# A change to a kernel

A Trainium2 kernel in Tile for eight cores. Each change is traced through the code before it is run; then its result is given, and at the end why.

## The inputs

From the reference program:

~~~python
kernel_name = 'mk_perceiver_d1_seqx_r4_3a2d67'
~~~

The reference program's inputs, by name, type and shape, before any split over the cores:

~~~text
x: bfloat16 [64, 64, 256]
ctx_1024: bfloat16 [64, 256, 256]
L0_xattn_Wq: bfloat16 [256, 256]
L0_xattn_bq: bfloat16 [256]
L0_xattn_Wk: bfloat16 [256, 256]
L0_xattn_bk: bfloat16 [256]
L0_xattn_Wv: bfloat16 [256, 256]
L0_xattn_bv: bfloat16 [256]
L0_xattn_Wo: bfloat16 [256, 256]
L0_xattn_bo: bfloat16 [256]
L0_attn_w_qkv: bfloat16 [256, 768]
L0_attn_b_qkv: bfloat16 [768]
L0_attn_w_out: bfloat16 [256, 256]
L0_attn_b_out: bfloat16 [256]
L0_ffn_w_gate: bfloat16 [1024, 256]
L0_ffn_w_up: bfloat16 [1024, 256]
L0_ffn_w_down: bfloat16 [256, 1024]
~~~

## The kernel

This version passes the check below.

~~~python
from contextlib import ExitStack
from concourse import mybir, bass
import concourse.tile as tile
from concourse.masks import make_identity
BF = mybir.dt.bfloat16
F16 = mybir.dt.float16
F32 = mybir.dt.float32
AF = mybir.ActivationFunctionType
OP = mybir.AluOpType
AX = mybir.AxisListType
PSUM = bass.MemoryType.PSUM
MAGIC = 1536.0
NEG = -1.0e38
EPS = 1e-5
CORES = [list(range(8))]
WARM = 8
DEFAULT = {"obv": "D", "fyc": "D", "fmx": "D", "h": "D", "fs": "D", "qd": "D", "kT": "D", "va": "A", "ox": "D", "yT": "D", "lnev": "D", "sqd": "D", "skd": "D", "svd": "A", "o2": "D", "wabs": "A", "wev": "D", "hi": "D"}
ORDER = """
dcon pcon warm dcon2 lnst0 lnst1 bipe lnrs0 pk01 bidv pk00 lnrs1 kT01 bip kT00@A lnxn0 pv00 bid lnxn1 lnpt0 va00
lnpt1 pv01 lnev0@A lnev1 wg1o pk11 va01 pv10 kT11 wabs q10 pv11 va10@D pk21 qd10 va11 pk20 kT21@A q00 kT20@A q11
qd00 pv30 qd11@A pk31 obv0 va30 s000 kT31@A s001 q01 e000 pv21 obv1@Q qd01 e001 s011 va21@D wps pk10 e011 wpt
s010 wg1 kT10 s201 e010 po00 obp0 e201 s101 obr0 wg1w po01 wg2o e101 xb3 wtern s100 xb0 s111 e100 pk30 xb1 nx0
pv20 e111 xb2 kT30 s110 va20 s211 e110 tx0 po10 ox0 e211 s300 po11 e300 s310 nx1 s200 e310 tx1 pw0 ox1 wtp e200
x10 pw1 st0 s311 x11 po20 e311 st1 s301 wev s210 ve0 wg2 e301 rs0 obp1 pv31 obr1 e210 po30 xn0 x1b0 va31 po21
x1b1 po31 nx2 nx3 tx2 pt0 ox2 tx3 pw2 yT0 ox3@A sk01 x12 sk00 st2 skd01@A x1b2 sq01 sq00 skd00 sqd01@A sv01
sqd00 pw3 svd01 sv00 x13 wg2w zs00 open svd00 st3 x1b3 ve1 rs1 zs01 ze00 xn1 ze01 pt1 p20 yT1 sk11 n20 sv10
skd11@A sq10 sv11 svd10 sqd10 p21 svd11 sk10 n21 t20 sq11 skd10 o20@A t21 sqd11@A o21 w20 w21 x20 zs11 x21 fst1
zs10 fyc1 frs1 ze11 fst0 fya1 frs0 ze10 fsc1 fmx1 fyc0@A p23 fyi1 fya0 p22 n23 fpt1 n22 t23 o23@A fyT1 t22 fsc0
w23 o22@A gu11 x23 fmx0@Q fyi0 fst3 fpt0 w22 sg11 gu10 fyT0 frs3 x22 fyc3 fst2 fya3 up11 frs2 fsc3 fyc2@A gu01
h11@Q fyi3 sg10 fya2 up10 fsc2 fpt3 fmx3@Q sg01 gu00 fyT3 fmx2@Q fyi2 up01 h10 am11 h01@Q gu30 sg00 am10 up00
fm1 fpt2 sg30 gu31 h00@Q fyT2 up30 hi1 am01 gu20 fs1@Q sg31 h30@Q am00 up31 ph1 fm0 sg20 gu21 h31@Q up20 hi0 hT1
ph0 am30 sg21 fs0@Q py1 h20@Q up21 hT0 am31 py0 h21@Q fin1 fm3 snd1 fin0 fs3@Q hi3@A am21 snd0 out1 am20 ph3 fm2
hi2 fs2@Q hT3 ph2 py3 hT2 py2 fin3 snd3 out0 fin2 snd2 out3 out2
"""
def input_shard_spec():
    a = ("core_a", "core_b", "hbm")
    return {
        "x": (a, None, None),
        "ctx_1024": (a, None, None),
        "L0_ffn_w_gate": (a, None),
        "L0_ffn_w_up": (a, None),
        "L0_ffn_w_down": (None, a),
    }
def kernel(tc, ins, outs):
    nc = tc.nc
    with (
        tc.tile_pool(name="cst", bufs=1) as cst,
        tc.tile_pool(name="big", bufs=1) as big,
        tc.tile_pool(name="wk", bufs=1) as wk,
        tc.tile_pool(name="psS", bufs=2, space=PSUM) as psS,
        tc.tile_pool(name="psM", bufs=4, space=PSUM) as psM,
    ):
        nc.scalar.preload_act_table_set("exp_and_others")
        x_sb = cst.tile([128, 4, 256], BF, name="x_sb")
        cT = cst.tile([128, 2, 2048], BF, name="cT")
        wT = cst.tile([128, 4, 2, 256], BF, name="wT")
        wqkv = cst.tile([128, 2, 768], BF, name="wqkv")
        wout = cst.tile([128, 2, 256], BF, name="wout")
        brow = cst.tile([4, 128], BF, name="brow")
        brow2 = cst.tile([8, 128], BF, name="brow2")
        bo_b = cst.tile([128, 2, 256], BF, name="bo_b")
        wgu = cst.tile([128, 2, 256], BF, name="wgu")
        wdn = cst.tile([128, 2, 128], BF, name="wdn")
        def rows(ap):
            return ap.rearrange("(c p) f -> p c f", p=128)
        cv = ins["ctx_1024"][:, :, :].rearrange("b t f -> (b t) f")
        xv = rows(ins["x"][:, :, :].rearrange("b t f -> (b t) f"))
        ld = nc.sync.dma_start
        def ldw(i):
            n = ["Wq", "Wk", "Wv", "Wo"][i]
            nc.sync.dma_start_transpose(out=wT[:, i], in_=ins["L0_xattn_" + n][:, :])
        def ldc(g):
            nc.sync.dma_start_transpose(out=cT[:, :, 512 * g : 512 * g + 512], in_=cv[512 * g : 512 * g + 512, :])
        lda = nc.scalar.dma_start
        ld(out=x_sb[:, 0:2], in_=xv[:, 0:2])
        def ldb(dst, n):
            lda(out=dst, in_=ins[n][:].rearrange("(c p) -> c p", p=128))
        ldb(brow[0:2, :], "L0_xattn_bq")
        ldb(brow[2:4, :], "L0_xattn_bk")
        lda(out=x_sb[:, 2:4], in_=xv[:, 2:4])
        ldb(brow2[0:2, :], "L0_xattn_bv")
        ldb(brow2[2:8, :], "L0_attn_b_qkv")
        ldw(1)
        ldc(0)
        ldw(0)
        ldw(2)
        ldc(1)
        ldc(2)
        ldw(3)
        ldc(3)
        lda(out=wgu[:, 0], in_=ins["L0_ffn_w_gate"][:, :])
        lda(out=wgu[:, 1], in_=ins["L0_ffn_w_up"][:, :])
        lda(out=wdn[:], in_=rows(ins["L0_ffn_w_down"][:, :]))
        for i, n in enumerate(["L0_xattn_bo", "L0_attn_b_out"]):
            ld(out=bo_b[:, i], in_=ins[n][:].unsqueeze(0).to_broadcast([128, 256]))
        ld(out=wqkv[:], in_=rows(ins["L0_attn_w_qkv"][:, :]))
        ld(out=wout[:], in_=rows(ins["L0_attn_w_out"][:, :]))
        mhalf = cst.tile([128, 4], F32, name="mhalf")
        nc.vector.memset(mhalf[:], -0.5)
        junk_in = cst.tile([128, 512], BF, name="junk_in")
        nc.vector.memset(junk_in[:], 1.0)
        wsum = cst.tile([128, 4], F32, name="wsum")
        nc.vector.memset(wsum[:], 0.0)
        ident = cst.tile([128, 128], BF, name="ident")
        make_identity(nc, ident[:])
        ones = cst.tile([128, 128], F32, name="ones")
        magic = cst.tile([128, 1], F32, name="magic")
        ident16 = cst.tile([128, 128], F16, name="ident16")
        mask8 = cst.tile([128, 8], F32, name="mask8")
        mask2 = cst.tile([128, 2], F32, name="mask2")
        vaug = big.tile([128, 16, 16, 17], BF, name="vaug")
        vaug2 = big.tile([128, 4, 16, 2, 17], BF, name="vaug2")
        cneg = cst.tile([128, 8, 64], BF, name="cneg")
        bias = cst.tile([128, 12], F32, name="bias")
        bmask = cst.tile([128, 4, 2], F32, name="bmask")
        orow = cst.tile([128, 2, 256], F32, name="orow")
        BQ, BK, BV, BQ2, BK2, BV2 = 0, 2, 4, 6, 8, 10
        xnT = big.tile([128, 2, 512], BF, name="xnT")
        qbd = big.tile([128, 2, 2, 512], BF, name="qbd")
        kT = big.tile([128, 2, 2048], BF, name="kT")
        rec_all = big.tile([128, 16, 8], F32, name="rec_all")
        xb = big.tile([128, 4, 256], F32, name="xb")
        x1 = big.tile([128, 4, 256], F32, name="x1")
        x1b = big.tile([128, 4, 256], F32, name="x1b")
        x2 = big.tile([128, 4, 256], F32, name="x2")
        mine = big.tile([128, 4, 256], BF, name="mine")
        wmean = cst.tile([128, 4], F32, name="wmean")
        wall = big.tile([128, 8, 6, 128], BF, name="wall")
        wparts = cst.tile([128, 8, 4], F32, name="wparts")
        wv3 = [wgu[:, 0], wgu[:, 1], wdn[:].rearrange("p c f -> p (c f)")]
        ov = outs[0][:, :, :].rearrange("b t f -> (b t) f").rearrange("(r c p) f -> c p r f", p=128, c=4)
        ops, T = {}, {}
        def op(*names):
            def deco(fn):
                for n in names:
                    key, idx = n if isinstance(n, tuple) else (n, ())
                    ops[key + "".join(map(str, idx))] = (fn, idx)
                return fn
            return deco
        def each(key, *dims):
            out = [()]
            for d in dims:
                out = [o + (k,) for o in out for k in range(d)]
            return [(key, o) for o in out]
        def psum(shape, key, dt=F32):
            T[key] = psM.tile(shape, dt, name="m" + key, tag="m")
            return T[key]
        def copy(eng, out, in_):
            if eng == "A":
                nc.scalar.copy(out, in_)
            else:
                nc.vector.tensor_copy(out, in_)
        def add_bias(eng, out, in_, col):
            if eng == "A":
                nc.scalar.activation(out, in_, AF.Identity, bias=bias[:, col : col + 1])
            else:
                nc.vector.tensor_scalar(out, in_, bias[:, col : col + 1], None, op0=OP.add)
        def q_blocks(eng, dst, src, col):
            for h in range(2):
                if eng == "A":
                    c = col if col < 2 else col - 4
                    nc.scalar.activation(
                        dst[:, h], src, AF.Identity, bias=bmask[:, c, h : h + 1], scale=mask2[:, h : h + 1]
                    )
                else:
                    nc.vector.tensor_scalar(
                        dst[:, h], src, bias[:, col : col + 1], mask2[:, h : h + 1], op0=OP.add, op1=OP.mult
                    )
        def wtile(shape, key, dt=BF, **kw):
            T[key] = wk.tile(shape, dt, name=key, **kw)
            return T[key]
        @op("dcon")
        def _(e):
            nc.vector.tensor_reduce(mask8[:], ident[:].rearrange("p (h e) -> p h e", e=16), axis=AX.X, op=OP.add)
            nc.vector.tensor_reduce(mask2[:], mask8[:].rearrange("p (j h) -> p h j", h=2), axis=AX.X, op=OP.add)
        @op("dcon2")
        def _(e):
            nc.vector.memset(ones[:], 1.0)
            nc.vector.memset(magic[:], MAGIC)
            nc.vector.tensor_copy(ident16[:], ident[:])
            nc.vector.memset(vaug[:, :, :, 16:17], 1.0)
        @op("pcon")
        def _(e):
            nc.gpsimd.memset(vaug2[:], 0.0)
            for b in range(2):
                nc.gpsimd.memset(vaug2[64 * b : 64 * b + 64, :, :, b, 16:17], 1.0)
            nc.gpsimd.memset(cneg[:], 0.0)
            for b in range(2):
                nc.gpsimd.affine_select(
                    out=cneg[64 * b : 64 * b + 64],
                    in_=cneg[64 * b : 64 * b + 64],
                    compare_op=OP.is_ge,
                    fill=NEG,
                    base=0,
                    pattern=[[0, 8], [1, 64]],
                    channel_multiplier=-1,
                )
        @op("warm")
        def _(e):
            junk_ps = psS.tile([128, 512], F32, name="junk_ps", tag="S")
            for _ in range(WARM):
                nc.tensor.matmul(junk_ps[:], ident[:], junk_in[:], start=True, stop=True)
        @op(*each("lnst", 2))
        def _(e, h):
            st, mv = wtile([128, 2, 6], f"lst{h}", F32), wtile([128, 2, 2], f"lmv{h}", F32)
            for i in range(2):
                nc.vector.bn_stats(st[:, i], x_sb[:, 2 * h + i])
            for i in range(2):
                nc.vector.bn_aggr(mv[:, i], st[:, i])
            nc.vector.tensor_scalar(wtile([128, 2], f"lve{h}", F32)[:], mv[:, :, 1], EPS, None, op0=OP.add)
        @op(*each("lnrs", 2))
        def _(e, h):
            nc.gpsimd.tensor_tensor(wtile([128, 2], f"lrs{h}", F32)[:], T[f"lve{h}"][:], mhalf[:, 0:2], op=OP.pow)
        def normal(dst, src, mv, rs):
            nc.vector.tensor_scalar(dst, src, mv, rs, op0=OP.subtract, op1=OP.mult)
        @op(*each("lnxn", 2))
        def _(e, h):
            xn = wtile([128, 2, 256], f"lxn{h}")
            for i in range(2):
                normal(xn[:, i], x_sb[:, 2 * h + i], T[f"lmv{h}"][:, i, 0:1], T[f"lrs{h}"][:, i : i + 1])
        @op(*each("lnpt", 2))
        def _(e, h):
            pt = psum([128, 2, 256], f"lpt{h}", BF)
            for i in range(2):
                for c in range(2):
                    nc.tensor.transpose(
                        pt[:, c, i * 128 : i * 128 + 128], T[f"lxn{h}"][:, i, c * 128 : c * 128 + 128], ident[:]
                    )
        @op(*each("lnev", 2))
        def _(e, h):
            copy(e, xnT[:, :, h * 256 : h * 256 + 256], T[f"lpt{h}"][:])
            if h == 1:
                nc.vector.tensor_scalar(wparts[:, 0], xnT[:, 0, 256:260], 0.0, None, op0=OP.mult)
        @op("bipe")
        def _(e):
            nc.tensor.transpose(psum([128, 4], "bi", BF)[:], brow[:], ident[0:4, 0:4])
        def masked_bias(i, c):
            nc.vector.tensor_tensor(
                bmask[:, 2 * i : 2 * i + 2],
                bias[:, c : c + 2].unsqueeze(2).to_broadcast([128, 2, 2]),
                mask2[:].unsqueeze(1).to_broadcast([128, 2, 2]),
                op=OP.mult,
            )
        @op("bidv")
        def _(e):
            nc.vector.tensor_copy(bias[:, 0:4], T["bi"][:])
            masked_bias(0, BQ)
        @op("bip")
        def _(e):
            nc.tensor.transpose(psum([128, 8], "bi2", BF)[:], brow2[:], ident[0:8, 0:8])
        @op("bid")
        def _(e):
            nc.vector.tensor_copy(bias[:, 4:12], T["bi2"][:])
            masked_bias(1, BQ2)
        @op(*each("obv", 2))
        def _(e, i):
            bv_b = wtile([128, 2, 128], f"bvb{i}")
            for hg in range(2):
                c = (BV, BV2)[i] + hg
                if e == "Q":
                    nc.gpsimd.tensor_scalar(bv_b[:, hg], ones[:], bias[:, c : c + 1], 1.0, op0=OP.mult, op1=OP.mult)
                else:
                    nc.vector.tensor_scalar(bv_b[:, hg], ones[:], bias[:, c : c + 1], None, op0=OP.mult)
        @op(*each("obp", 2))
        def _(e, i):
            pr = psum([128, 256], f"obp{i}")
            W = (wT[:, 3], wout)[i]
            for hg in range(2):
                nc.tensor.matmul(pr[:], T[f"bvb{i}"][:, hg], W[:, hg], start=hg == 0, stop=hg == 1)
        @op(*each("obr", 2))
        def _(e, i):
            nc.vector.tensor_tensor(orow[:, i], T[f"obp{i}"][:], bo_b[:, i], op=OP.add)
        @op(*each("xb", 4))
        def _(e, g):
            nc.gpsimd.tensor_tensor(xb[:, g], x_sb[:, g], orow[:, 0], op=OP.add)
        @op(*each("q", 2, 2))
        def _(e, hg, h):
            pq = psum([128, 256], f"q{hg}{h}")
            for ic in range(2):
                nc.tensor.matmul(
                    pq[:],
                    wT[:, 0, ic, hg * 128 : hg * 128 + 128],
                    xnT[:, ic, h * 256 : h * 256 + 256],
                    start=ic == 0,
                    stop=ic == 1,
                )
        @op(*each("qd", 2, 2))
        def _(e, hg, h):
            q_blocks(e, qbd[:, hg, :, h * 256 : h * 256 + 256], T[f"q{hg}{h}"][:], BQ + hg)
        @op(*each("pk", 4, 2))
        def _(e, g, hg):
            pk = psum([128, 512], f"pk{g}{hg}")
            for ic in range(2):
                nc.tensor.matmul(
                    pk[:],
                    wT[:, 1, ic, hg * 128 : hg * 128 + 128],
                    cT[:, ic, g * 512 : g * 512 + 512],
                    start=ic == 0,
                    stop=ic == 1,
                )
        @op(*each("kT", 4, 2))
        def _(e, g, hg):
            add_bias(e, kT[:, hg, g * 512 : g * 512 + 512], T[f"pk{g}{hg}"][:], BK + hg)
        @op(*each("pv", 4, 2))
        def _(e, g, b):
            pv = psum([128, 2, 256], f"pv{g}{b}")
            for kc in range(2):
                for ic in range(2):
                    c = 4 * g + 2 * b + kc
                    nc.tensor.matmul(
                        pv[:, kc], cT[:, ic, c * 128 : c * 128 + 128], wT[:, 2, ic], start=ic == 0, stop=ic == 1
                    )
        @op(*each("va", 4, 2))
        def _(e, g, b):
            c0 = 4 * g + 2 * b
            copy(e, vaug[:, c0 : c0 + 2, :, 0:16], T[f"pv{g}{b}"][:].rearrange("p k (h e) -> p k h e", e=16))
        @op(*each("s", 4, 2, 2))
        def _(e, g, b, jp):
            bb = 2 * g + b
            s = T[f"s{g}{b}{jp}"] = psS.tile([128, 2, 2, 2, 2, 64], F32, name="s", tag="S")
            for kc in range(2):
                for hg in range(2):
                    for jj in range(2):
                        r = 64 * jp + 32 * jj
                        nc.tensor.matmul(
                            s[:, jj, kc, hg],
                            kT[r : r + 32, hg, bb * 256 + kc * 128 : bb * 256 + kc * 128 + 128],
                            qbd[r : r + 32, hg, :, bb * 64 : bb * 64 + 64],
                            start=True,
                            stop=True,
                            tile_position=(r, 0),
                        )
        @op(*each("e", 4, 2, 2))
        def _(e, g, b, jp):
            ex = wtile([128, 2, 2, 2, 2, 64], f"e{g}{b}{jp}")
            nc.scalar.activation(ex[:], T[f"s{g}{b}{jp}"][:], AF.Exp, scale=0.25)
        @op(*each("po", 4, 2))
        def _(e, g, b):
            if b == 0:
                psum([128, 2, 8, 17], f"po{g}")
            for i in range(8):
                for hg in range(2):
                    for kc in range(2):
                        nc.tensor.matmul(
                            T[f"po{g}"][64 * hg : 64 * hg + 64, b, i],
                            T[f"e{g}{b}{i // 4}"][:, (i // 2) % 2, kc, hg, i % 2],
                            vaug[:, 4 * g + 2 * b + kc, 8 * hg + i],
                            start=kc == 0,
                            stop=kc == 1,
                        )
        def normalize(v, slot, key):
            on = wtile([128, 2, 8, 16], key)
            nc.vector.reciprocal(rec_all[:, slot : slot + 2], v[:, :, :, 16])
            nc.vector.tensor_tensor(
                on[:],
                v[:, :, :, 0:16],
                rec_all[:, slot : slot + 2].unsqueeze(3).to_broadcast([128, 2, 8, 16]),
                op=OP.mult,
            )
        def out_T(key, on):
            pt = psum([128, 2, 128], key, BF)
            for b in range(2):
                nc.tensor.transpose(pt[:, b], on[:, b].rearrange("p i e -> p (i e)"), ident[:])
        def out_T2(e, key, pt):
            oT = wtile([128, 2, 128], key)
            copy(e, oT[:].rearrange("p h (b q) -> p h b q", b=2), pt[:].rearrange("p b (h q) -> p h b q", h=2))
        def out_proj(key, oT, W):
            pw = psum([128, 256], key)
            for hg in range(2):
                nc.tensor.matmul(pw[:], oT[:, hg], W[:, hg], start=hg == 0, stop=hg == 1)
        @op(*each("nx", 4))
        def _(e, g):
            normalize(T[f"po{g}"][:], 2 * g, f"on{g}")
        @op(*each("tx", 4))
        def _(e, g):
            out_T(f"tx{g}", T[f"on{g}"])
        @op(*each("ox", 4))
        def _(e, g):
            out_T2(e, f"oT{g}", T[f"tx{g}"])
        @op(*each("pw", 4))
        def _(e, g):
            out_proj(f"pw{g}", T[f"oT{g}"], wT[:, 3])
        @op(*each("x1", 4))
        def _(e, g):
            nc.vector.tensor_tensor(x1[:, g], T[f"pw{g}"][:], xb[:, g], op=OP.add)
        @op(*each("x1b", 4))
        def _(e, g):
            nc.gpsimd.tensor_tensor(x1b[:, g], x1[:, g], orow[:, 1], op=OP.add)
        @op(*each("st", 4))
        def _(e, g):
            if f"bst{g // 2}" not in T:
                wtile([128, 2, 6], f"bst{g // 2}", F32)
                wtile([128, 2, 2], f"bmv{g // 2}", F32)
            st, mv = T[f"bst{g // 2}"], T[f"bmv{g // 2}"]
            nc.vector.bn_stats(st[:, g % 2], x1[:, g])
            nc.vector.bn_aggr(mv[:, g % 2], st[:, g % 2])
        @op(*each("ve", 2))
        def _(e, f):
            nc.vector.tensor_scalar(wtile([128, 2], f"bve{f}", F32)[:], T[f"bmv{f}"][:, :, 1], EPS, None, op0=OP.add)
        @op(*each("rs", 2))
        def _(e, f):
            nc.gpsimd.tensor_tensor(wtile([128, 2], f"brs{f}", F32)[:], T[f"bve{f}"][:], mhalf[:, 0:2], op=OP.pow)
        @op(*each("xn", 2))
        def _(e, f):
            xn = wtile([128, 2, 256], f"xn{f}")
            for i in range(2):
                normal(xn[:, i], x1[:, 2 * f + i], T[f"bmv{f}"][:, i, 0:1], T[f"brs{f}"][:, i : i + 1])
        @op(*each("pt", 2))
        def _(e, f):
            pt = psum([128, 2, 256], f"pt{f}", BF)
            for i in range(2):
                for c in range(2):
                    nc.tensor.transpose(
                        pt[:, c, i * 128 : i * 128 + 128], T[f"xn{f}"][:, i, c * 128 : c * 128 + 128], ident[:]
                    )
        @op(*each("yT", 2))
        def _(e, f):
            copy(e, wtile([128, 2, 256], f"yT{f}")[:], T[f"pt{f}"][:])
        def proj(key, f, c):
            p = psum([128, 256], key)
            for ic in range(2):
                nc.tensor.matmul(
                    p[:], wqkv[:, ic, c * 128 : c * 128 + 128], T[f"yT{f}"][:, ic], start=ic == 0, stop=ic == 1
                )
        @op(*each("sq", 2, 2))
        def _(e, f, hg):
            proj(f"sq{f}{hg}", f, hg)
        @op(*each("sk", 2, 2))
        def _(e, f, hg):
            proj(f"sk{f}{hg}", f, 2 + hg)
        @op(*each("sqd", 2, 2))
        def _(e, f, hg):
            q_blocks(e, wtile([128, 2, 256], f"qb{f}{hg}")[:], T[f"sq{f}{hg}"][:], BQ2 + hg)
        @op(*each("skd", 2, 2))
        def _(e, f, hg):
            add_bias(e, wtile([128, 256], f"k2{f}{hg}")[:], T[f"sk{f}{hg}"][:], BK2 + hg)
        @op(*each("sv", 2, 2))
        def _(e, f, g):
            pv = psum([128, 256], f"sv{f}{g}")
            for ic in range(2):
                nc.tensor.matmul(
                    pv[:],
                    T[f"yT{f}"][:, ic, g * 128 : g * 128 + 128],
                    wqkv[:, ic, 512:768],
                    start=ic == 0,
                    stop=ic == 1,
                )
        @op(*each("svd", 2, 2))
        def _(e, f, g):
            for b in range(2):
                r = slice(64 * b, 64 * b + 64)
                copy(e, vaug2[r, 2 * f + g, :, b, 0:16], T[f"sv{f}{g}"][r].rearrange("p (h e) -> p h e", e=16))
        @op(*each("zs", 2, 2))
        def _(e, f, jp):
            s = T[f"zs{f}{jp}"] = psS.tile([128, 2, 2, 2, 2, 64], F32, name="zs", tag="S")
            for jj in range(2):
                nc.tensor.matmul(
                    s[:, jj].rearrange("p g a h q -> p (g a h q)"),
                    ident[:],
                    cneg[:].rearrange("p h q -> p (h q)"),
                    start=True,
                    stop=False,
                    skip_group_check=True,
                )
            for g in range(2):
                for hg in range(2):
                    for b in range(2):
                        t0 = g * 128 + b * 64
                        for jj in range(2):
                            r = 64 * jp + 32 * jj
                            nc.tensor.matmul(
                                s[64 * b : 64 * b + 64, jj, g, hg],
                                T[f"k2{f}{hg}"][r : r + 32, t0 : t0 + 64],
                                T[f"qb{f}{hg}"][r : r + 32, :, t0 : t0 + 64],
                                start=False,
                                stop=True,
                                skip_group_check=True,
                                tile_position=(r, 64 * b),
                            )
        @op(*each("ze", 2, 2))
        def _(e, f, jp):
            ex = wtile([128, 2, 2, 2, 2, 64], f"ze{f}{jp}")
            nc.scalar.activation(ex[:], T[f"zs{f}{jp}"][:], AF.Exp, scale=0.25)
        @op(*each("p2", 4))
        def _(e, t):
            po = psum([128, 8, 2, 17], f"p2{t}")
            for i in range(8):
                for hg in range(2):
                    nc.tensor.matmul(
                        po[64 * hg : 64 * hg + 64, i],
                        T[f"ze{t // 2}{i // 4}"][:, (i // 2) % 2, t % 2, hg, i % 2],
                        vaug2[:, t, 8 * hg + i],
                        start=True,
                        stop=True,
                    )
        @op(*each("n2", 4))
        def _(e, t):
            normalize(T[f"p2{t}"][:].rearrange("p i b e -> p b i e"), 8 + 2 * t, f"on2{t}")
        @op(*each("t2", 4))
        def _(e, t):
            out_T(f"t2{t}", T[f"on2{t}"])
        @op(*each("o2", 4))
        def _(e, t):
            out_T2(e, f"oT2{t}", T[f"t2{t}"])
        @op(*each("w2", 4))
        def _(e, t):
            out_proj(f"w2{t}", T[f"oT2{t}"], wout)
        @op(*each("x2", 4))
        def _(e, t):
            nc.vector.tensor_tensor(x2[:, t], T[f"w2{t}"][:], x1b[:, t], op=OP.add)
        @op("wabs")
        def _(e):
            for i, v in enumerate(wv3):
                if e == "A":
                    junk = wtile([128, 256], f"junk{i}")
                    nc.scalar.activation(junk[:], v, AF.Abs, accum_out=wsum[:, i : i + 1])
                else:
                    nc.vector.tensor_reduce(
                        wsum[:, i : i + 1], v, axis=AX.X, op=OP.add, apply_absolute_value=True
                    )
        @op("wps")
        def _(e):
            nc.tensor.matmul(psum([128, 4], "wps")[:], ones[:], wsum[:], start=True, stop=True)
        @op("wpt")
        def _(e):
            nc.vector.tensor_copy(wtile([128, 4], "wpart", F32)[:], T["wps"][:])
        stack = ExitStack()
        held = {}
        def open_cc(outs_, n):
            held["cc"] = stack.enter_context(tc.collective(replica_groups=CORES, shared_outs=outs_, sems=n))
        @op("wg1o")
        def _(e):
            open_cc([wparts[:]], 1)
        @op("wg1")
        def _(e):
            cc = held["cc"]
            held["inc"] = cc.remote_dma_broadcast_einops(
                wparts[:], T["wpart"][:], remote_sem=cc.sems[0], repeat="R p c -> S p R c"
            )
        @op("wg1w")
        def _(e):
            held["cc"].wait_inc(held["cc"].sems[0], held["inc"], acquire=[wparts[:]])
            stack.close()
        @op("wtern")
        def _(e):
            winv = wtile([128, 4], "winv", F32)
            nc.vector.tensor_reduce(wmean[:], wparts[:].rearrange("p r c -> p c r"), axis=AX.X, op=OP.add)
            nc.vector.tensor_scalar(wmean[:], wmean[:], 1.0 / 262144.0, EPS, op0=OP.mult, op1=OP.max)
            nc.vector.reciprocal(winv[:], wmean[:])
            tern, tpos, tneg = (wtile([128, 6, 128], k) for k in ("tern", "tpos", "tneg"))
            for i, v in enumerate(wv3):
                for t, thr, cmp in ((tpos, 0.5, OP.is_gt), (tneg, -0.5, OP.is_lt)):
                    nc.vector.tensor_scalar(
                        t[:, 2 * i : 2 * i + 2].rearrange("p c f -> p (c f)"),
                        v,
                        winv[:, i : i + 1],
                        thr,
                        op0=OP.mult,
                        op1=cmp,
                    )
            nc.vector.tensor_tensor(tern[:], tpos[:], tneg[:], op=OP.subtract)
        @op("wtp")
        def _(e):
            pt6 = psum([128, 6, 128], "wtp", BF)
            for k in range(6):
                nc.tensor.transpose(pt6[:, k], T["tern"][:, k], ident[:])
        @op("wev")
        def _(e):
            copy(e, wtile([128, 6, 128], "wmine")[:], T["wtp"][:])
        @op("wg2o")
        def _(e):
            open_cc([wall[:]], 1)
        @op("wg2")
        def _(e):
            cc = held["cc"]
            held["inc"] = cc.remote_dma_broadcast_einops(
                wall[:], T["wmine"][:], remote_sem=cc.sems[0], repeat="R p k c -> S p R k c"
            )
        @op("wg2w")
        def _(e):
            held["cc"].wait_inc(held["cc"].sems[0], held["inc"], acquire=[wall[:]])
            stack.close()
        @op(*each("fst", 4))
        def _(e, t):
            st, mv, ve = (wtile([128, k], f"c{n}{t}", F32) for n, k in (("st", 6), ("mv", 2), ("ve", 1)))
            wtile([128, 10], f"mx{t}", F32)
            nc.vector.bn_stats(st[:], x2[:, t])
            nc.vector.bn_aggr(mv[:], st[:])
            nc.vector.tensor_scalar(ve[:], mv[:, 1:2], EPS, None, op0=OP.add)
        @op(*each("frs", 4))
        def _(e, t):
            nc.gpsimd.tensor_tensor(wtile([128, 1], f"crs{t}", F32)[:], T[f"cve{t}"][:], mhalf[:, 0:1], op=OP.pow)
        @op(*each("fyc", 4))
        def _(e, t):
            yc = wtile([128, 256], f"yc{t}", F32)
            if e == "A":
                nc.scalar.activation(yc[:], x2[:, t], AF.Identity, bias=T[f"cmv{t}"][:, 0:1], scale=-1.0)
            else:
                nc.vector.tensor_scalar(
                    yc[:], x2[:, t], T[f"cmv{t}"][:, 0:1], -1.0, op0=OP.subtract, op1=OP.mult
                )
        @op(*each("fya", 4))
        def _(e, t):
            nc.vector.tensor_reduce(
                T[f"mx{t}"][:, 0:1], T[f"yc{t}"][:], axis=AX.X, op=OP.max, apply_absolute_value=True
            )
        @op(*each("fsc", 4))
        def _(e, t):
            mx, rs = T[f"mx{t}"], T[f"crs{t}"]
            nc.vector.tensor_scalar(mx[:, 0:1], mx[:, 0:1], rs[:], EPS, op0=OP.mult, op1=OP.max)
            nc.vector.reciprocal(mx[:, 1:2], mx[:, 0:1])
            nc.vector.tensor_scalar(mx[:, 1:2], mx[:, 1:2], rs[:], -127.0, op0=OP.mult, op1=OP.mult)
        @op(*each("fyi", 4))
        def _(e, t):
            nc.vector.tensor_scalar(
                wtile([128, 256], f"yi{t}", F16)[:], T[f"yc{t}"][:], T[f"mx{t}"][:, 1:2], MAGIC, op0=OP.mult, op1=OP.add
            )
        @op(*each("fmx", 4))
        def _(e, t):
            mx = T[f"mx{t}"]
            (nc.gpsimd if e == "Q" else nc.vector).tensor_scalar(
                mx[:, 2:4], wmean[:, 0:2], mx[:, 0:1], 1.0 / 127.0, op0=OP.mult, op1=OP.mult
            )
        @op(*each("fpt", 4))
        def _(e, t):
            pt = psum([128, 2, 128], f"fpt{t}", F16)
            for c in range(2):
                nc.tensor.transpose(pt[:, c], T[f"yi{t}"][:, c * 128 : c * 128 + 128], ident16[:])
        @op(*each("fyT", 4))
        def _(e, t):
            nc.vector.tensor_scalar(
                wtile([128, 2, 128], f"fyT{t}")[:], T[f"fpt{t}"][:], MAGIC, 127.0, op0=OP.subtract, op1=OP.min
            )
        @op(*each("gu", 4, 2))
        def _(e, t, h):
            p = T[f"gu{t}{h}"] = psS.tile([128, 2, 512], F32, name="gu", tag="S")
            for m in range(2):
                for ic in range(2):
                    nc.tensor.matmul(
                        p[:, m],
                        T[f"fyT{t}"][:, ic],
                        wall[:, 4 * h : 4 * h + 4, 2 * m + ic],
                        start=ic == 0,
                        stop=ic == 1,
                    )
        @op(*each("sg", 4, 2))
        def _(e, t, h):
            sg = wtile([128, 512], f"sg{t}{h}", tag="sg", bufs=3)
            nc.scalar.activation(sg[:], T[f"gu{t}{h}"][:, 0], AF.Silu, scale=T[f"mx{t}"][:, 2:3])
        @op(*each("up", 4, 2))
        def _(e, t, h):
            nc.scalar.copy(wtile([128, 512], f"up{t}{h}", tag="up", bufs=3)[:], T[f"gu{t}{h}"][:, 1])
        @op(*each("h", 4, 2))
        def _(e, t, h):
            if f"h{t}" not in T:
                wtile([128, 1024], f"h{t}")
            (nc.gpsimd if e == "Q" else nc.vector).tensor_tensor(
                T[f"h{t}"][:, h * 512 : h * 512 + 512], T[f"up{t}{h}"][:], T[f"sg{t}{h}"][:], op=OP.mult
            )
        @op(*each("am", 4, 2))
        def _(e, t, h):
            nc.vector.tensor_reduce(
                T[f"mx{t}"][:, 7 + h : 8 + h],
                T[f"h{t}"][:, h * 512 : h * 512 + 512],
                axis=AX.X,
                op=OP.max,
                apply_absolute_value=True,
            )
        @op(*each("fm", 4))
        def _(e, t):
            mx = T[f"mx{t}"]
            nc.vector.tensor_tensor(mx[:, 7:8], mx[:, 7:8], mx[:, 8:9], op=OP.max)
            nc.vector.tensor_scalar(mx[:, 4:5], mx[:, 7:8], mx[:, 3:4], EPS, op0=OP.mult, op1=OP.max)
            nc.vector.reciprocal(mx[:, 5:6], mx[:, 4:5])
            nc.vector.tensor_scalar(mx[:, 5:6], mx[:, 5:6], mx[:, 3:4], 127.0, op0=OP.mult, op1=OP.mult)
        @op(*each("hi", 4))
        def _(e, t):
            hi, h, sc = wtile([128, 1024], f"hi{t}", F16, tag="hi", bufs=2), T[f"h{t}"], T[f"mx{t}"][:, 5:6]
            if e == "A":
                nc.scalar.activation(hi[:], h[:], AF.Identity, bias=magic[:], scale=sc)
            else:
                nc.vector.tensor_scalar(hi[:], h[:], sc, MAGIC, op0=OP.mult, op1=OP.add)
        @op(*each("ph", 4))
        def _(e, t):
            pth = psum([128, 8, 128], f"ph{t}", F16)
            for c in range(8):
                nc.tensor.transpose(pth[:, c], T[f"hi{t}"][:, c * 128 : c * 128 + 128], ident16[:])
        @op(*each("hT", 4))
        def _(e, t):
            hT = wtile([128, 8, 128], f"hT{t}", tag="hT", bufs=2)
            nc.vector.tensor_scalar(hT[:], T[f"ph{t}"][:], MAGIC, 127.0, op0=OP.subtract, op1=OP.min)
        @op(*each("py", 4))
        def _(e, t):
            py = psum([128, 256], f"py{t}")
            for c in range(8):
                nc.tensor.matmul(
                    py[:],
                    T[f"hT{t}"][:, c],
                    wall[:, c, 4:6].rearrange("p k c -> p (k c)"),
                    start=c == 0,
                    stop=c == 7,
                )
        @op(*each("fs", 4))
        def _(e, t):
            mx = T[f"mx{t}"]
            (nc.gpsimd if e == "Q" else nc.vector).tensor_scalar(
                mx[:, 6:7], wmean[:, 2:3], mx[:, 4:5], 1.0 / 127.0, op0=OP.mult, op1=OP.mult
            )
        @op(*each("fin", 4))
        def _(e, t):
            mx = T[f"mx{t}"]
            nc.vector.scalar_tensor_tensor(
                mine[:, t], T[f"py{t}"][:], mx[:, 6:7], x2[:, t], op0=OP.mult, op1=OP.add
            )
        ev = [big.tile([128, 8, 256], BF, name=f"every{t}") for t in range(4)]
        sent = {}
        @op("open")
        def _(e):
            open_cc([v[:] for v in ev], 4)
        @op(*each("snd", 4))
        def _(e, t):
            cc = held["cc"]
            sent[t] = cc.remote_dma_broadcast_einops(
                ev[t][:], mine[:, t], remote_sem=cc.sems[t], repeat="R p f -> S p R f"
            )
        @op(*each("out", 4))
        def _(e, t):
            held["cc"].wait_inc(held["cc"].sems[t], sent[t], acquire=[ev[t][:]])
            nc.sync.dma_start(out=ov[t], in_=ev[t][:])
        ET = mybir.EngineType
        with tc.manual_schedule(engines={ET.PE, ET.Activation, ET.DVE, ET.Pool}), stack:
            for o in ORDER.split():
                key, _, eng = o.partition("@")
                fn, idx = ops[key]
                fn(eng or DEFAULT.get(key.rstrip("0123456789")), *idx)
~~~

## The check

Each version is built for the chip and then run in the instruction-level simulator with its race detector on. The run must end, and the outputs must be finite and agree with the reference within bounds. A version can fail by a data race, a semaphore race, a deadlock, NaN or inf, wrong values, a read of memory that it has not written, or a refusal by the build. The simulator fills memory that was never written with NaN and refuses most reads of bytes that still belong to an earlier tile. Tile gives a tile its slot at its first write; tiles of one tag take their slots in the order in which the code first writes them, while other ready work may be reordered; a deadlock over slots is found when the kernel is built. The race detector takes semaphore waits and drains, with what follows from them, as order. Queue order serves between TensorE's matmuls and transposes, except in the row-tile case below; on another engine it does not order a compute instruction's write after an earlier compute instruction's read, whatever the distance. It also counts as data races, when nothing orders them, two engines on one PSUM bank and 32-partition quadrant, reads included; two matmuls from different row tiles of one tiling mode into one bank and quadrant; and two Pool instructions in which different Q7 cores both read or both write the same 16 partitions, the cores being counted from each operand's start partition. A wait on an engine's compute instruction covers its earlier compute instructions. Most reads of SBUF or PSUM bytes last written under another tensor's name are refused, padding included.

## Change 1, to the kernel above

~~~diff
--- before.py
+++ after.py
@@ -12,6 +12,7 @@
 MAGIC = 1536.0
 NEG = -1.0e38
 EPS = 1e-5
+SAFE_LO, SAFE_HI = 2.0**-60, 2.0**60
 CORES = [list(range(8))]
 WARM = 8
 DEFAULT = {"obv": "D", "fyc": "D", "fmx": "D", "h": "D", "fs": "D", "qd": "D", "kT": "D", "va": "A", "ox": "D", "yT": "D", "lnev": "D", "sqd": "D", "skd": "D", "svd": "A", "o2": "D", "wabs": "A", "wev": "D", "hi": "D"}
@@ -25,12 +26,12 @@
 x1b1 po31 nx2 nx3 tx2 pt0 ox2 tx3 pw2 yT0 ox3@A sk01 x12 sk00 st2 skd01@A x1b2 sq01 sq00 skd00 sqd01@A sv01
 sqd00 pw3 svd01 sv00 x13 wg2w zs00 open svd00 st3 x1b3 ve1 rs1 zs01 ze00 xn1 ze01 pt1 p20 yT1 sk11 n20 sv10
 skd11@A sq10 sv11 svd10 sqd10 p21 svd11 sk10 n21 t20 sq11 skd10 o20@A t21 sqd11@A o21 w20 w21 x20 zs11 x21 fst1
-zs10 fyc1 frs1 ze11 fst0 fya1 frs0 ze10 fsc1 fmx1 fyc0@A p23 fyi1 fya0 p22 n23 fpt1 n22 t23 o23@A fyT1 t22 fsc0
-w23 o22@A gu11 x23 fmx0@Q fyi0 fst3 fpt0 w22 sg11 gu10 fyT0 frs3 x22 fyc3 fst2 fya3 up11 frs2 fsc3 fyc2@A gu01
-h11@Q fyi3 sg10 fya2 up10 fsc2 fpt3 fmx3@Q sg01 gu00 fyT3 fmx2@Q fyi2 up01 h10 am11 h01@Q gu30 sg00 am10 up00
-fm1 fpt2 sg30 gu31 h00@Q fyT2 up30 hi1 am01 gu20 fs1@Q sg31 h30@Q am00 up31 ph1 fm0 sg20 gu21 h31@Q up20 hi0 hT1
-ph0 am30 sg21 fs0@Q py1 h20@Q up21 hT0 am31 py0 h21@Q fin1 fm3 snd1 fin0 fs3@Q hi3@A am21 snd0 out1 am20 ph3 fm2
-hi2 fs2@Q hT3 ph2 py3 hT2 py2 fin3 snd3 out0 fin2 snd2 out3 out2
+zs10 fyc1 frs1 ze11 fst0 fya1 frs0 ze10 fsc1 fmx1 fyc0@A p23 fyi1 fya0 p22 n23 fpt1 n22 ck t23 o23@A fyT1 t22
+fsc0 w23 o22@A gu11 x23 fmx0@Q fyi0 fst3 fpt0 w22 sg11 gu10 fyT0 frs3 x22 fyc3 fst2 fya3 up11 frs2 fsc3 fyc2@A
+gu01 h11@Q fyi3 sg10 fya2 up10 fsc2 fpt3 fmx3@Q sg01 gu00 fyT3 fmx2@Q fyi2 up01 h10 am11 h01@Q gu30 sg00 am10
+up00 fm1 fpt2 sg30 gu31 h00@Q fyT2 up30 hi1 am01 gu20 fs1@Q sg31 h30@Q am00 up31 ph1 fm0 sg20 gu21 h31@Q up20
+hi0 hT1 ph0 am30 sg21 fs0@Q py1 h20@Q up21 hT0 am31 py0 h21@Q fin1 fm3 cka cks snd1 fin0 fs3@Q hi3@A am21 snd0
+out1 am20 ph3 fm2 hi2 fs2@Q hT3 ph2 py3 hT2 py2 fin3 snd3 out0 fin2 snd2 out3 out2 ckw ckp ckf
 """
 def input_shard_spec():
     a = ("core_a", "core_b", "hbm")
@@ -713,23 +714,152 @@
                 mine[:, t], T[f"py{t}"][:], mx[:, 6:7], x2[:, t], op0=OP.mult, op1=OP.add
             )
         ev = [big.tile([128, 8, 256], BF, name=f"every{t}") for t in range(4)]
+        counts = cst.tile([128, 8, 4], F32, name="counts")
         sent = {}
         @op("open")
         def _(e):
-            open_cc([v[:] for v in ev], 4)
-        @op(*each("snd", 4))
-        def _(e, t):
+            open_cc([v[:] for v in ev] + [counts[:]], 5)
+        def send(t):
             cc = held["cc"]
             sent[t] = cc.remote_dma_broadcast_einops(
                 ev[t][:], mine[:, t], remote_sem=cc.sems[t], repeat="R p f -> S p R f"
             )
-        @op(*each("out", 4))
-        def _(e, t):
+        def store(t):
             held["cc"].wait_inc(held["cc"].sems[t], sent[t], acquire=[ev[t][:]])
             nc.sync.dma_start(out=ov[t], in_=ev[t][:])
+        @op(*each("snd", 4))
+        def _(e, t):
+            send(t)
+        @op(*each("out", 4))
+        def _(e, t):
+            store(t)
+        flag = cst.tile([128, 1], mybir.dt.int32, name="flag")
+        @op("ck")
+        def _(e):
+            r = rec_all[:].rearrange("p a b -> p (a b)")
+            cl, ok = wtile([128, 128], "ckc", F32), wtile([128, 128], "cko", F32)
+            nc.gpsimd.tensor_scalar(cl[:], r, SAFE_LO, SAFE_HI, op0=OP.max, op1=OP.min)
+            nc.gpsimd.tensor_tensor(ok[:], cl[:], r, op=OP.is_equal)
+        @op("cka")
+        def _(e):
+            n = wtile([128, 4], "ckn", F32)
+            nc.vector.tensor_copy(n[:], wsum[:])
+            nc.scalar.activation(wtile([128, 128], "ckj")[:], T["cko"][:], AF.Identity, accum_out=n[:, 0:1])
+        @op("cks")
+        def _(e):
+            cc = held["cc"]
+            held["n"] = cc.remote_dma_broadcast_einops(
+                counts[:], T["ckn"][:], remote_sem=cc.sems[4], repeat="R p c -> S p R c"
+            )
+        @op("ckw")
+        def _(e):
+            held["cc"].wait_inc(held["cc"].sems[4], held["n"], acquire=[counts[:]])
+        @op("ckp")
+        def _(e):
+            nc.tensor.matmul(psum([128, 8], "ckp")[:], ones[:], counts[:, :, 0], start=True, stop=True)
+        @op("ckf")
+        def _(e):
+            n = wtile([128, 1], "cks", F32)
+            nc.vector.tensor_reduce(n[:], T["ckp"][:], axis=AX.X, op=OP.add)
+            nc.vector.tensor_scalar(flag[:], n[:], 8 * 128 * 128 - 0.5, None, op0=OP.is_lt)
         ET = mybir.EngineType
         with tc.manual_schedule(engines={ET.PE, ET.Activation, ET.DVE, ET.Pool}), stack:
             for o in ORDER.split():
                 key, _, eng = o.partition("@")
                 fn, idx = ops[key]
                 fn(eng or DEFAULT.get(key.rstrip("0123456789")), *idx)
+        def run(*keys):
+            for key in keys:
+                fn, idx = ops[key]
+                fn(DEFAULT.get(key.rstrip("0123456789")), *idx)
+        def exp_rows(src, dst, tag):
+            mx = wtile([128, 2], f"smx{tag}", F32)
+            nc.vector.tensor_reduce(mx[:, 0:1], src, axis=AX.X, op=OP.max)
+            nc.vector.tensor_scalar(mx[:, 1:2], mx[:, 0:1], -0.25, None, op0=OP.mult)
+            nc.scalar.activation(dst, src, AF.Exp, bias=mx[:, 1:2], scale=0.25)
+        def safe_cross(g, b, jp):
+            bb = 2 * g + b
+            ex = wtile([128, 2, 2, 2, 2, 64], f"e{g}{b}{jp}")
+            for jj in range(2):
+                r = 64 * jp + 32 * jj
+                for hg in range(2):
+                    s = psS.tile([128, 256], F32, name="sx", tag="S")
+                    nc.tensor.matmul(
+                        s[:],
+                        qbd[r : r + 32, hg, :, bb * 64 : bb * 64 + 64],
+                        kT[r : r + 32, hg, bb * 256 : bb * 256 + 256],
+                        start=True,
+                        stop=True,
+                        tile_position=(r, 0),
+                    )
+                    p = wtile([128, 256], "sp")
+                    exp_rows(s[:], p[:], "x")
+                    pt = psum([128, 2, 128], "sxt", BF)
+                    for kc in range(2):
+                        nc.tensor.transpose(pt[:, kc], p[:, kc * 128 : kc * 128 + 128], ident[:])
+                    nc.vector.tensor_copy(ex[:, jj, :, hg].rearrange("p k h q -> p k (h q)"), pt[:])
+        def safe_self(f, jp, cq):
+            ex = wtile([128, 2, 2, 2, 2, 64], f"ze{f}{jp}")
+            for jj in range(2):
+                r = 64 * jp + 32 * jj
+                for g in range(2):
+                    for hg in range(2):
+                        p = wtile([128, 2, 64], "spz")
+                        for b in range(2):
+                            t0 = g * 128 + b * 64
+                            s = psS.tile([128, 64], F32, name="sz", tag="S")
+                            nc.tensor.matmul(
+                                s[:],
+                                T[f"qb{f}{hg}"][r : r + 32, :, t0 : t0 + 64],
+                                T[f"k2{f}{hg}"][r : r + 32, t0 : t0 + 64],
+                                start=True,
+                                stop=True,
+                                tile_position=(r, 0),
+                            )
+                            m = wtile([128, 64], "szm", F32)
+                            nc.vector.tensor_tensor(m[:], s[:], cq[:], op=OP.add)
+                            exp_rows(m[:], p[:, b], "z")
+                        pt = psum([128, 128], "szt", BF)
+                        nc.tensor.transpose(pt[:], p[:].rearrange("p b k -> p (b k)"), ident[:])
+                        nc.vector.tensor_copy(ex[:, jj, g, hg].rearrange("p h q -> p (h q)"), pt[:])
+        unsafe = nc.values_load(flag[0:1, 0:1])
+        with tc.If(unsafe > 0):
+            cq = wtile([128, 64], "cq", F32)
+            nc.gpsimd.memset(cq[:], 0.0)
+            for h in range(2):
+                nc.gpsimd.affine_select(
+                    out=cq[64 * h : 64 * h + 64],
+                    in_=cq[64 * h : 64 * h + 64],
+                    compare_op=OP.is_ge,
+                    fill=NEG,
+                    base=0,
+                    pattern=[[-1, 64]],
+                    channel_multiplier=1,
+                )
+            for g in range(4):
+                for b in range(2):
+                    for jp in range(2):
+                        safe_cross(g, b, jp)
+                    run(f"po{g}{b}")
+                run(f"nx{g}", f"tx{g}", f"ox{g}", f"pw{g}", f"x1{g}", f"x1b{g}", f"st{g}")
+            for f in range(2):
+                run(f"ve{f}", f"rs{f}", f"xn{f}", f"pt{f}", f"yT{f}")
+                for h in range(2):
+                    run(f"sq{f}{h}", f"sqd{f}{h}", f"sk{f}{h}", f"skd{f}{h}", f"sv{f}{h}", f"svd{f}{h}")
+                for jp in range(2):
+                    safe_self(f, jp, cq)
+                for t in (2 * f, 2 * f + 1):
+                    run(f"p2{t}", f"n2{t}", f"t2{t}", f"o2{t}", f"w2{t}", f"x2{t}")
+            for t in range(4):
+                for k in ("fst", "frs", "fyc", "fya", "fsc", "fyi", "fmx", "fpt", "fyT"):
+                    run(f"{k}{t}")
+                for h in range(2):
+                    run(f"gu{t}{h}", f"sg{t}{h}", f"up{t}{h}", f"h{t}{h}", f"am{t}{h}")
+                for k in ("fm", "hi", "ph", "hT", "py", "fs", "fin"):
+                    run(f"{k}{t}")
+            with tc.collective(replica_groups=CORES, shared_outs=[v[:] for v in ev], sems=4) as cc:
+                held["cc"] = cc
+                for t in range(4):
+                    send(t)
+                for t in range(4):
+                    store(t)
~~~

### Trace

1. The diff, in order.
- `SAFE_LO, SAFE_HI`: two constants.
- `ORDER`: inserts `ck` after `n22`, `cka cks` after `fm3`, and `ckw ckp ckf` at the end. The other tokens are only re-wrapped.
- `counts` [128, 8, 4] F32 in `cst`. `open` takes it as a fifth shared output, with 5 semaphores.
- `snd` and `out` become wrappers of `send` and `store`.
- `flag` [128, 1] int32, and the ops `ck`, `cka`, `cks`, `ckw`, `ckp`, `ckf`, with wk tags `ckc`, `cko`, `ckn`, `ckj`, `cks` and one psM tile.
- After the schedule: helpers, `values_load` of `flag`, and a `tc.If` that recomputes attention and the FFN with max subtraction and a further collective. Its new tags are `sp`, `spz`, `szm`, `smxx`, `smxz`, `cq`; PSUM `sx` and `sz` go in tag `S`, `sxt` and `szt` in tag `m`.

2. Is every byte of `rec_all` written before `ck` reads it? `nx` g writes slots 2g and 2g+1: g=0 gives 0,1 and g=3 gives 6,7. `n2` t writes 8+2t and 9+2t: t=0 gives 8,9 and t=3 gives 14,15. `nx3` stands early in ORDER; `n20`, `n21`, `n23`, `n22` all precede `ck`. So 16 × 8 = 128 columns on 128 partitions are written, under the name `rec_all`. No uninitialised read occurs.

3. Are the Pool operands of `ck` legal? `cl`, `r` and `ok` are fp32 SBUF tiles, so no PSUM is touched. All operands start at partition 0 with 128 partitions, so each Q7 core keeps its own 16. The read of `cl` after its write is tracked by Tile, which emits the semaphore. Whether Pool takes `max`, `min` and `is_equal` is not stated by the Trainium skill; the unchanged code runs `tensor_scalar` and `tensor_tensor` there with other ALU ops. Nothing printed refuses it.

4. `cka`: `n` first receives `wsum[:]`, whose four columns were zeroed and then partly filled by `wabs`. ACT then writes `accum_out=n[:, 0:1]`. Does an old value in column 0 spoil the count? If the accumulator output replaces the value, it is 128 per partition. If it were added, the old value is a sum of absolute values, so the count would be at least 128. Both leave the flag clear. `ckj` is a BF main output with an F32 accumulator, the same form as `junk` in `wabs`. The DVE-to-ACT write order on `n` is a tracked dependency.

5. `cks` sends `ckn` [128, 4] into `counts` with `"R p c -> S p R c"`, the shape used for `wparts`: 8 × 4 = 32 values per partition. `held["cc"]` at that point is the one from `open`, because `open` comes after `wg2w` closed the previous collective. Semaphore index 4 is the fifth of 5; `snd0..3` use 0 to 3. Each semaphore has one broadcast and one `wait_inc`, so no increment of another transfer can meet a wait.

6. `ckw` waits with `acquire=[counts[:]]`, and only then does `ckp` read `counts[:, :, 0]`. Column 0 of each of 8 ranks is covered by the full-tile broadcast. `counts` has no local write before `open`; neither does `wall`, which is opened in the same way, and the remote writes are the first writes. The read is of arrived bytes.

7. `ckp`: `ones` is [128, 128] F32, the moving operand [128, 8] F32, the output [128, 8] F32 of 32 bytes in one bank, `start=True, stop=True`. Each column is 128 × 128 = 16384, and `ckf` sums eight to 131072. The threshold is 131071.5, exact in fp32, so `is_lt` gives 0. `flag` is int32 in SBUF, written whole on 128 partitions. The matmul-to-DVE hop is tracked.

8. Could any reciprocal leave [2^-60, 2^60]? Cross attention sums 256 exponentials and self attention at most 64, including the diagonal. A sum outside that range would need scores of more than about 41 × 4 in size. After layer normalisation that is implausible for drawn inputs. The forecast is therefore the untaken branch.

9. Can the new queue entries block? Pool has `ck` after `n22`, needing only earlier DVE writes. ACT has `cka` before `hi3@A`, needing `ck` and a DVE copy already in code order. `cks` needs `cka`. `ckw`, `ckp`, `ckf` come last, after all sends on every core. No dependency points forward in ORDER.

10. PSUM slots inside the branch. `po{g}` is held for both b while `sxt` cycles through `m`: one held of four, so slots come free. `sx` and `sz` in `S` are read by DVE or ACT before two more are needed. Size: `S` is 2 × 2 banks and `m` 4 × 1, eight banks as before; `sxt` takes 512 bytes, `szt` 256.

11. wk tags inside the branch. `e000` and its kind are allocated again under a one-slot tag; the old tile's last reader, `po`, is earlier in code, so its release precedes. `h{t}` and `bst{f}` are found in `T` and the old tile is written again, with no newer tile under that tag. `sp` is read by two transposes before the next `sp`. No slot cycle appears. SBUF growth is about 3 KiB, and the named tiles total far below 208 KiB.

12. Key lookup in `run`: `"o20".rstrip(...)` gives `"o"`, hence `None`, and `copy(None, ...)` falls to VectorE. `x10` and `x1b0` are registered names. No KeyError arises at build.

13. Branch matmuls: `qbd[r : r + 32, hg, :, ...]` is a stationary operand with free shape [2, 64], 128 columns, steps inside the partition. The Trainium skill describes operands as a start and up to 4-D element steps, so the form is expressible. K=32 at `tile_position=(r, 0)` matches the start partition r, one of 0, 32, 64, 96. Successive row tiles write separate PSUM tiles, whose reuse waits for the readers. `exp_rows` uses F32 SBUF `[128, 1]` bias; `m` takes one PSUM input and one SBUF input.

14. The collective within `tc.If`: the condition derives from all-rank `counts`, so every core takes the same side. The collective from `open` is closed when `stack` exits, before `values_load`. How the builder balances semaphores over an untaken block that holds a collective is not in the printed lines; no verdict rests on it.

15. Weighing: the executed path adds a count, one broadcast on its own semaphore, a small matmul and a flag of 0. The outputs are computed by the same instructions as before. The riskiest new access is the read of `counts`, closed by `wait_inc(held["cc"].sems[4], held["n"], acquire=[counts[:]])`. A build refusal over the conditional block remains the main residual doubt. The forecast is a pass.

Verdict before the run: it passes the check (chance of passing: 70 in 100).

### Result

The version was refused by the build.

~~~text
AssertionError: tensor_tensor on nc.gpsimd: is_equal with in0 dt.float32, in1 dt.float32 and out dt.float32 has no Pool-engine datapath: with a floating-point out the Pool engine runs only pow, or add, subtract and mult on floating-point inputs (neuron-cc: NCC_IBIR766 "the Pool engine only supports pow/add/subtract/mult for float TensorTensor", or NCC_IXCG966 / NCC_IXCG083 when in0 is a 32- or 64-bit integer); use nc.vector.tensor_tensor
~~~

## Trying a fix

The message refuses a `tensor_tensor` on `nc.gpsimd` with `is_equal`, both inputs and the output float32: with a floating-point output Pool runs only pow, or add, subtract and mult. The change adds one such line, in `ck`: `nc.gpsimd.tensor_tensor(ok[:], cl[:], r, op=OP.is_equal)`. Its operands are `ckc` and `cko`, both F32, and a view of the F32 `rec_all`. Step 3 raised the question for this line and let it pass. The other Pool `tensor_tensor` calls use add, mult or pow. The clamp above it is a `tensor_scalar`, built first and not refused. The comparison has to yield the same 1.0 or 0.0 per column for `cka` to count, so it belongs on VectorE, which the message names; the clamp can stay on Pool.

~~~diff
--- before.py
+++ after.py
@@ -740,5 +740,5 @@
             cl, ok = wtile([128, 128], "ckc", F32), wtile([128, 128], "cko", F32)
             nc.gpsimd.tensor_scalar(cl[:], r, SAFE_LO, SAFE_HI, op0=OP.max, op1=OP.min)
-            nc.gpsimd.tensor_tensor(ok[:], cl[:], r, op=OP.is_equal)
+            nc.vector.tensor_tensor(ok[:], cl[:], r, op=OP.is_equal)
         @op("cka")
         def _(e):
~~~

VectorE takes the comparison, with both SBUF inputs starting at partition 0. It now waits for the Pool clamp, which needs only reciprocals already ahead of it, so no cycle forms; no tile or byte is added. The count stays 8 × 16384 = 131072 and the flag 0. The refusal came early in the schedule, so it may hide others: `values_load`, the stationary operand with two free dimensions in the branch, or the collective inside `tc.If`. These doubts keep the chance moderate. Chance of passing: 66 in 100.

The patched version was refused by the build.

~~~text
AssertionError: matmul: the stationary operand (lhsT) lowers to [[2048, 32], [512, 2], [1, 64]], which must be a [K, M] pattern with exactly one free dimension (got 3 dims including the partition dim); slice or rearrange lhsT so its free dims merge (the compiler back end: "RHS AP can only have one free dimension")
~~~

### A second try, on top of the first

The first fault is gone and the build got further: a second one that it hid now shows. The stationary operand must have one free dimension, and this one lowers to [[2048, 32], [512, 2], [1, 64]]. In `safe_cross` that is `qbd[r : r + 32, hg, :, bb * 64 : bb * 64 + 64]`: a row of `qbd` is 2 × 2 × 512 = 2048 elements, 32 partitions are taken, and two runs of 64 lie 512 apart, so they cannot merge. `safe_self` repeats the slip with `T[f"qb{f}{hg}"]`, whose two runs lie 256 apart. The change adds both. Each needs an operand of one run while all 128 output partitions stay covered. Two matmuls, one per half `h`, into partitions 64h to 64h + 63 supply that without a staging tile, in the form `zs` already uses.

~~~diff
--- before.py
+++ after.py
@@ -785,12 +785,13 @@
                 for hg in range(2):
                     s = psS.tile([128, 256], F32, name="sx", tag="S")
-                    nc.tensor.matmul(
-                        s[:],
-                        qbd[r : r + 32, hg, :, bb * 64 : bb * 64 + 64],
-                        kT[r : r + 32, hg, bb * 256 : bb * 256 + 256],
-                        start=True,
-                        stop=True,
-                        tile_position=(r, 0),
-                    )
+                    for h in range(2):
+                        nc.tensor.matmul(
+                            s[64 * h : 64 * h + 64],
+                            qbd[r : r + 32, hg, h, bb * 64 : bb * 64 + 64],
+                            kT[r : r + 32, hg, bb * 256 : bb * 256 + 256],
+                            start=True,
+                            stop=True,
+                            tile_position=(r, 64 * h),
+                        )
                     p = wtile([128, 256], "sp")
                     exp_rows(s[:], p[:], "x")
@@ -809,12 +810,13 @@
                             t0 = g * 128 + b * 64
                             s = psS.tile([128, 64], F32, name="sz", tag="S")
-                            nc.tensor.matmul(
-                                s[:],
-                                T[f"qb{f}{hg}"][r : r + 32, :, t0 : t0 + 64],
-                                T[f"k2{f}{hg}"][r : r + 32, t0 : t0 + 64],
-                                start=True,
-                                stop=True,
-                                tile_position=(r, 0),
-                            )
+                            for h in range(2):
+                                nc.tensor.matmul(
+                                    s[64 * h : 64 * h + 64],
+                                    T[f"qb{f}{hg}"][r : r + 32, h, t0 : t0 + 64],
+                                    T[f"k2{f}{hg}"][r : r + 32, t0 : t0 + 64],
+                                    start=True,
+                                    stop=True,
+                                    tile_position=(r, 64 * h),
+                                )
                             m = wtile([128, 64], "szm", F32)
                             nc.vector.tensor_tensor(m[:], s[:], cq[:], op=OP.add)
~~~

Each stationary operand is now 32 partitions by one run of 64, and its output starts at partition 0 or 64, matching the second tile position. The two `start=True` matmuls write different quadrants, so neither clears the other's bits, and both stay in one row tile. No tile is added; the reader waits for both halves. The branch is built past its first matmul for the first time, so its later operands, slots and its collective remain untested. Chance of passing: 67 in 100.

The patched version passed the check.

The run confirms that the whole version builds and passes; it was not run on a chip. The patches cure both faults, and the Pool comparison is given up. Whether the fallback computes right values stays unproven, since the forecast leaves the branch untaken. "The refusal came early in the schedule" is false: `ck` stands in the tenth of fifteen `ORDER` lines. No further place to mend shows.

## Why change 1 failed

The rule that decides the first refusal comes from the message: on Pool, a `tensor_tensor` with a floating-point output has a short list of ALU operations, and comparisons are not on it. Before the change the Pool calls of that form kept to `OP.pow`, `OP.add` and `OP.mult`. The check is on engine, operation and dtypes, so values, slots and order play no part. The Pool `tensor_scalar` with `OP.max` and `OP.min` stays in the patched version, so the build accepts it.

The rule that decides the second also comes from its message: the stationary operand of a matmul without `perf_mode=DoubleRow`, as all are here, must be partitions by exactly one free dimension, after dimensions that can merge have merged. The moving operand is not so limited. The unchanged `s` and `zs` pass the two-run slices of `qbd` and `qb` as moving operands and keep one run of `kT` or `k2` stationary. The fallback swaps these roles to put queries on the output partitions, which takes that protection away.

On a chip. The build refuses this version, so no program exists and nothing reaches a chip.

The trace in hindsight. Step 3 went wrong. It asked the right question, "Whether Pool takes `max`, `min` and `is_equal`", and closed it with "Nothing printed refuses it", which takes the absence of a rule for permission. The comfort that unchanged code runs those forms "with other ALU ops" was not followed up. `is_equal` was a new operation on that engine and form, which pointed at the line without proving the refusal.

Step 13 went wrong as well. It saw the "free shape [2, 64]" of the stationary operand and concluded that "the form is expressible" from the general limit of four dimensions. The unchanged matmuls pass one free run as the stationary operand, so this form was new too. The second run showed the refusal.

Step 15 placed its doubt about a refusal on the conditional block as a whole, not on `ck`, and named no operand inside the block. The patched version keeps `tc.If` and its collective, and the build accepts them.

Step 4 was also loose: had the accumulator added to the old `wsum` value, "the flag clear" could have hidden a failed element, so that case was no reassurance about the guard.

Step 8's bound is loose: with 256 equal terms, scores near 36 × 4 already carry the sum past 2^60.

Step 11 is wrong that the named tiles total "far below 208 KiB". With one slot per tag, or as many as `bufs` says, the unchanged tiles already come to about 200 KiB per partition, of which the sixteen `e` tiles alone take 32 KiB. The growth of about 3 KiB still fits, but with little to spare.

To carry over. When a change puts an elementwise operation on the Pool engine, check the combination of instruction form, ALU operation and dtypes: a floating-point-output `tensor_tensor` there takes pow, or add, subtract and mult on floating-point inputs, and a comparison such as `is_equal` is refused. When a change swaps the roles of matmul operands, check that the new stationary operand merges to one free dimension.
